# A change to a kernel

A Trainium2 kernel in raw Bass. Each change is traced through the code before it is run; then its result is given, and at the end why.

## The inputs

The reference program's inputs, by name, type and shape:

~~~text
L0_attn_hidden_states: float32 [2, 2048, 256]
L0_attn_Wq: float32 [256, 256]
L0_attn_bq: float32 [256]
L0_attn_Wqa: float32 [256, 16]
L0_attn_bqa: float32 [16]
L0_attn_Wk: float32 [256, 256]
L0_attn_bk: float32 [256]
L0_attn_Wka: float32 [256, 16]
L0_attn_bka: float32 [16]
L0_attn_Wt: float32 [256, 256]
L0_attn_bt: float32 [256]
L0_ffn_norm_weight: float32 [256]
L0_ffn_router_w: float32 [8, 256]
L0_ffn_sw1: float32 [256, 1024]
L0_ffn_sb1: float32 [1024]
L0_ffn_sw2: float32 [1024, 256]
L0_ffn_sb2: float32 [256]
L0_ffn_ew1: float32 [8, 256, 1024]
L0_ffn_eb1: float32 [8, 1024]
L0_ffn_ew2: float32 [8, 1024, 256]
L0_ffn_eb2: float32 [8, 256]
~~~

## The kernel

This version passes the check below. Parts that the changes do not touch are left out, as marked.

~~~python
from contextlib import ExitStack
import numpy as np
import concourse.bass as bass
from concourse import mybir
ALU = mybir.AluOpType
ACT = mybir.ActivationFunctionType
F32 = mybir.dt.float32
I32 = mybir.dt.int32
U32 = mybir.dt.uint32
X = mybir.AxisListType.X
P = 128
D, KD = 256, 2
H, MH = 1024, 8
E = 8
NH = 16
B, S = 2, 2048
T = B * S
NT = T // P
CH = 8
NC = NT // CH
BLK = 256
NB = (2 * T - E) // BLK + E
NBP = NB + 1
SH = S // BLK
W2 = KD * H
WROW = 2 * W2
EPS_LN, EPS_RMS, EPS_W = 1e-5, 1e-8, 1e-6
SCALE = float(D // NH) ** -0.5
MAXT = S * B // BLK
C_ID, C_TRI, C_ONE = 0, P, 2 * P
C_EYE = 3 * P
C_HM = C_EYE + KD * D
C_SEL = C_HM + KD * NH
C_IOTA = C_SEL + 2 * NH
C_SCAN = C_IOTA + NT * E
C_THR = C_SCAN + E * NT
C_BLK = C_THR + E * MAXT
C_HALF = C_BLK + NBP * E
C_ALL = C_HALF + NT
A_WQ, A_WK, A_WT = 0, KD * D, 2 * KD * D
A_WQT, A_WKT = 3 * KD * D, 4 * KD * D
A_WQA = 5 * KD * D
A_WKA = A_WQA + KD * 32
A_BQ = A_WKA + KD * 32
A_BK = A_BQ + KD
A_NW = A_BK + KD
A_RW = A_NW + KD
A_BQA = A_RW + KD * E
A_BKA = A_BQA + 1
A_ALL = A_BKA + 1
def build(nc, x, consts, attn, bt, wpack, b1pack, b2pack, out):
    with ExitStack() as ctx:
        def sb(name, shape, dt=F32):
            return ctx.enter_context(nc.sbuf_tensor(name, shape, dt))
        def ps(name, shape):
            return ctx.enter_context(nc.psum_tensor(name, shape, F32))
        def sem(name):
            return ctx.enter_context(nc.semaphore(name))
        xs = nc.dram_tensor("expert_in", [NB * BLK, D], F32).ap()
        ys = nc.dram_tensor("expert_out", [NB * BLK, D], F32).ap()
        x_sb = sb("x_sb", [P, NT, D])
        z_sb = sb("z_sb", [P, NT, D])
        xT = sb("xT", [P, KD, T])
        cst = sb("cst", [P, C_ALL])
        att = sb("att", [P, A_ALL])
        bt_bc = sb("bt_bc", [P, D])
        cbc = sb("cbc", [P, B, D])
# ... lines 68 to 73 left out
        var = sb("var", [P, NT])
        vare = sb("vare", [P, NT])
        rstd = sb("rstd", [P, NT])
        rr = sb("rr", [P, NT])
        rr2 = sb("rr2", [P, NT])
        rr3 = sb("rr3", [P, NT])
        zscale = sb("zscale", [P, NT])
        aq = sb("aq", [P, KD, 32])
        bk_ = sb("bk_", [P, KD, B * 32])
        gk = sb("gk", [P, KD, B, 32])
        prob = sb("prob", [64, S])
        eT = sb("eT", [P, S // P, B * NH])
        pool_sb = sb("pool_sb", [P, KD, B * NH])
        dtmp = sb("dtmp", [P, KD, B, NH])
        dred = sb("dred", [P, KD, B])
        pq = sb("pq", [P, KD, B])
        pk = sb("pk", [P, KD, B])
        small = sb("small", [64, 8])
        sel = sb("sel", [64, 2 * NH])
        fold = sb("fold", [P, 2, KD, B, D])
        gt, mt = fold[:, 0], fold[:, 1]
        pr = sb("pr", [P, NT, E])
        pr2 = sb("pr2", [P, NT, E])
        ra = sb("ra", [P, NT, E])
        oh1 = sb("oh1", [P, NT, E])
# ... lines 99 to 118 left out
        psT = ps("psT", [P, 2, 512])
        psU = ps("psU", [P, 4, 512])
        psD = ps("psD", [P, 2, 512])
        ident = cst[:, C_ID:C_ID + P]
# ... lines 123 to 126 left out
        wk = att[:, A_WK:A_WK + KD * D].rearrange("p (k n) -> p k n", k=KD)
        wt = att[:, A_WT:A_WT + KD * D].rearrange("p (k n) -> p k n", k=KD)
        wqT = att[:, A_WQT:A_WQT + KD * D].rearrange("p (k n) -> p k n", k=KD)
        wkT = att[:, A_WKT:A_WKT + KD * D].rearrange("p (k n) -> p k n", k=KD)
        wqa = att[:, A_WQA:A_WQA + KD * 32].rearrange("p (k n) -> p k n", k=KD)
        wka = att[:, A_WKA:A_WKA + KD * 32].rearrange("p (k n) -> p k n", k=KD)
        rwT = att[:, A_RW:A_RW + KD * E].rearrange("p (k n) -> p k n", k=KD)
        hm = cst[:, C_HM:C_HM + KD * NH].rearrange("p (k h) -> p k h", k=KD)
        eye = cst[:, C_EYE:C_EYE + KD * D].rearrange("p (k n) -> p k n", k=KD)
        logits = psD[:, 0, 0:NT * E]
        x_rows = x.rearrange("b (t p) d -> p (b t) d", p=P)
        out_rows = out.rearrange("b (t p) d -> p (b t) d", p=P)
        xs_rows = xs.rearrange("(n p) d -> p n d", p=P)
        ys_rows = ys.rearrange("(n p) d -> p n d", p=P)
        xs_zero = xs.rearrange("(p n) d -> p (n d)", p=P)
        ZW = NB * BLK * D // P
# ... lines 143 to 148 left out
        zero_made, zero_filled = sem("zero_made"), sem("zero_filled")
        dve_step, pool_step = sem("dve_step"), sem("pool_step")
        var_ready, rstd_ready = sem("var_ready"), sem("rstd_ready")
        xn_ready, xnT_ps, xnT_ready = sem("xn_ready"), sem("xnT_ps"), sem("xnT_ready")
        fold_ps, fold_sb = sem("fold_ps"), sem("fold_sb")
        score_ps, bias_ready, prob_ready = sem("score_ps"), sem("bias_ready"), sem("prob_ready")
        sel_ready, probT_ps, probT_ready = sem("sel_ready"), sem("probT_ps"), sem("probT_ready")
        pooled_ps, pooled_sb = sem("pooled_ps"), sem("pooled_sb")
        headed_ps, headed_sb = sem("headed_ps"), sem("headed_sb")
        mix_ready, m_ps, m_ready, cbc_ready = sem("mix_ready"), sem("m_ps"), sem("m_ready"), sem("cbc_ready")
        xc_ready, proj_ps, x1_ready = sem("xc_ready"), sem("proj_ps"), sem("x1_ready")
        var2_ready, zscale_ready = sem("var2_ready"), sem("zscale_ready")
        z_ready, zT_ps, zT_ready = sem("z_ready"), sem("zT_ps"), sem("zT_ready")
        logits_ps, el_ready, onehot_ready = sem("logits_ps"), sem("el_ready"), sem("onehot_ready")
        rank_ps, routed = sem("rank_ps"), sem("routed")
        scattered = sem("scattered")
        up_ps, hid_ready, down_done, out_done = sem("up_ps"), sem("hid_ready"), sem("down_done"), sem("out_done")
        blkT_ps, blkT_ready = sem("blkT_ps"), sem("blkT_ready")
        bias_added = sem("bias_added")
        gathered = [sem(f"gathered{r}") for r in range(4)]
# ... lines 169 to 171 left out
        def _(sp):
            for c in range(NC):
                sp.dma_start(x_sb[:, c * CH:(c + 1) * CH, :],
                             x_rows[:, c * CH:(c + 1) * CH, :]).then_inc(x_loaded[c], 16)
            sp.dma_start(w[:, 1, :], wpack[E]).then_inc(w_loaded[1], 16)
            sp.dma_start(b1[:, 1, :], b1pack[E]).then_inc(w_loaded[1], 16)
# ... lines 178 to 185 left out
            def weights(j, s):
                e = sp.value_load(eid[0:1, bass.ds(j, 1)], min_val=0, max_val=E - 1)
                sp.dma_start(w[:, s, :], wpack[bass.ds(e, 1)].rearrange("a p n -> (a p) n")).then_inc(w_loaded[s], 16)
                sp.dma_start(b1[:, s, :], b1pack[bass.ds(e, 1)].rearrange("a p n -> (a p) n")).then_inc(w_loaded[s], 16)
                return e
            def rows(j, s):
                sp.dma_start(xin[:, s, :, :], xs_rows[:, bass.ds(2 * j, 2), :]).then_inc(xin_loaded[s], 16)
            def second_bias(e, s):
                sp.dma_start(b2[:, s, :], b2pack[bass.ds(e, 1), :].to_broadcast([P, D])).then_inc(b2_loaded[s], 16)
            def store(j, s):
                sp.dma_start(ys_rows[:, bass.ds(2 * j, 2), :], yo[:, s, :, :]).then_inc(y_stored[s], 16)
# ... lines 197 to 202 left out
            sp.wait_ge(down_done, SH)
            e1 = weights(1, 1)
            sp.wait_ge(bias_added, SH)
            second_bias(e1, 1)
            def step(j, s):
                sp.wait_ge(down_done, SH - 1 + j)
                e = weights(j, s)
                rows(j, s)
                sp.wait_ge(out_done, SH - 1 + j)
                second_bias(e, s)
                store(j - 2, s)
            with sp.Fori(0, (NB - 3) // 2) as i:
                step(2 * i + 2, 0)
                step(2 * i + 3, 1)
# ... lines 217 to 225 left out
            with sp.Fori(0, SH) as i:
                for b in range(B):
                    sp.wait_ge(combined, 4 * i + 2 * b + 2)
                    sp.dma_start(out_rows[:, bass.ds(2 * i + b * (NT // B), 2), :],
                                 x_sb[:, bass.ds(2 * i + b * (NT // B), 2), :]).then_inc(out_stored, 16)
            sp.wait_ge(out_stored, 16 * 2 * SH)
        @block.gpsimd
        def _(pool):
            nc.gpsimd.memset(hid[:], 0.0).then_inc(zero_made, 1)
            count = [0]
            def link(ins):
                count[0] += 1
                ins.then_inc(pool_step, 1)
                pool.wait_ge(pool_step, count[0])
            half = cst[:, C_HALF:C_HALF + CH]
            pool.wait_ge(cst_loaded, 16)
            for c in range(NC):
                a, z = c * CH, (c + 1) * CH
                pool.wait_ge(var_ready, c + 1)
                nc.gpsimd.tensor_tensor(rstd[:, a:z], vare[:, a:z], half, ALU.pow).then_inc(rstd_ready, 1)
            pool.wait_ge(cbc_ready, 1)
            pool.wait_ge(xn_ready, NT)
            for t in range(NT):
                nc.gpsimd.tensor_tensor(x_sb[:, t, :], x_sb[:, t, :], cbc[:, t // (NT // B), :],
                                        ALU.add).then_inc(xc_ready, 1)
            for c in range(NC):
                a, z = c * CH, (c + 1) * CH
                pool.wait_ge(var2_ready, c + 1)
                link(nc.gpsimd.tensor_tensor(rr[:, a:z], vare[:, a:z], half, ALU.pow))
                link(nc.gpsimd.tensor_tensor(rr2[:, a:z], rr[:, a:z], rr[:, a:z], ALU.mult))
                link(nc.gpsimd.tensor_tensor(rr2[:, a:z], rr2[:, a:z], var[:, a:z], ALU.mult))
                link(nc.gpsimd.tensor_scalar(rr2[:, a:z], rr2[:, a:z], EPS_RMS, None, ALU.add))
                link(nc.gpsimd.tensor_tensor(rr3[:, a:z], rr2[:, a:z], half, ALU.pow))
                nc.gpsimd.tensor_tensor(zscale[:, a:z], rr3[:, a:z], rr[:, a:z], ALU.mult).then_inc(zscale_ready, 1)
            pool.wait_ge(zero_filled, 16 * (-(-ZW // (MH * BLK))))
            pool.wait_ge(routed, 1)
            for t in range(NT):
                for k in range(2):
                    nc.gpsimd.indirect_dma_start(
                        xs, bass.IndirectOffsetOnAxis(pos[:, k, t:t + 1], 0), z_sb[:, t, :], None
                    ).then_inc(scattered, 16)
            pool.wait_ge(y_stored[0], 16 * ((NB + 1) // 2))
            pool.wait_ge(y_stored[1], 16 * (NB // 2))
            for n in range(NT):
                i, q = divmod(n, 4)
                t = 2 * i + q % 2 + (q // 2) * (NT // B)
                if n >= 4:
                    pool.wait_ge(combined, n - 3)
                for k in range(2):
                    nc.gpsimd.indirect_dma_start(
# ... lines 276 to 278 left out
        def _(pe):
            mm = nc.tensor.matmul
            pe.wait_ge(att_loaded, 16)
            pe.wait_ge(cst_loaded, 16)
            for k in range(KD):
                for n in range(KD):
# ... lines 285 to 291 left out
            for q in range(NT // 2):
                pe.wait_ge(xn_ready, 2 * q + 2)
                if q >= 2:
                    pe.wait_ge(xnT_ready, q - 1)
                for tt in range(2):
                    for k in range(KD):
# ... lines 298 to 300 left out
            def scores(lhs):
                for g in range(4):
                    for b in range(B):
                        for k in range(KD):
                            last = mm(psU[32 * b:32 * b + 32, g, :], lhs(k, b),
                                      xT[:, k, b * S + g * 512:b * S + (g + 1) * 512],
                                      start=(k == 0), stop=(k == KD - 1))
                last.then_inc(score_ps, 1)
            def pool_tokens(r):
                pe.wait_ge(prob_ready, r + 1)
                pe.wait_ge(sel_ready, r + 1)
                for i in range(S // P):
                    last = mm(psD[:, 0, 32 * i:32 * i + 32], prob[:, i * P:(i + 1) * P], sel[:, :],
                              start=True, stop=True)
                last.then_inc(probT_ps, 1)
                pe.wait_ge(probT_ready, r + 1)
                for k in range(KD):
                    for b in range(B):
                        o = 128 + k * B * NH + b * NH
                        for i in range(S // P):
                            last = mm(psD[:, 1, o:o + NH], z_sb[:, b * (S // P) + i, k * P:(k + 1) * P],
                                      eT[:, i, b * NH:(b + 1) * NH], start=(i == 0), stop=(i == S // P - 1))
                last.then_inc(pooled_ps, 1)
                pe.wait_ge(pooled_sb, r + 1)
                wmat = (wq, wk)[r]
                for n in range(KD):
                    for k in range(KD):
                        last = mm(psD[:, 1, 256 + 32 * n:288 + 32 * n], wmat[:, k, n * P:(n + 1) * P],
                                  pool_sb[:, k, :], start=(k == 0), stop=(k == KD - 1))
                last.then_inc(headed_ps, 1)
            pe.wait_ge(fold_sb, 1)
            pe.wait_ge(xnT_ready, NT // 2)
            scores(lambda k, b: aq[:, k, :])
            pool_tokens(0)
            pe.wait_ge(headed_sb, 1)
            for k in range(KD):
                for n in range(KD):
                    mm(psD[:, 1, 64 * k:64 * k + 64], wkT[:, n, k * P:(k + 1) * P],
                       gk[:, n, :, :].rearrange("p b h -> p (b h)"), start=(n == 0), stop=(n == KD - 1))
            for b in range(B):
                for n in range(KD):
                    last = mm(psD[32 * b:32 * b + 32, 1, 384:385], gk[:, n, b, :], att[:, A_BK + n:A_BK + n + 1],
                              start=(n == 0), stop=(n == KD - 1))
            last.then_inc(fold_ps, 1)
            pe.wait_ge(fold_sb, 2)
            scores(lambda k, b: bk_[:, k, 32 * b:32 * b + 32])
            pool_tokens(1)
            pe.wait_ge(mix_ready, 1)
            for b in range(B):
                for k in range(KD):
# ... lines 351 to 356 left out
            last.then_inc(m_ps, 1)
            pe.wait_ge(m_ready, 1)
            def project(q):
                if q >= 4:
                    pe.wait_ge(x1_ready, q - 3)
                for tt in range(2):
                    t = 2 * q + tt
                    for k in range(KD):
                        last = mm(psU[:, q % 4, tt * D:(tt + 1) * D], xT[:, k, t * P:(t + 1) * P],
                                  mt[:, k, t // (NT // B), :], start=(k == 0), stop=(k == KD - 1))
                last.then_inc(proj_ps, 1)
            def turn_z(q):
                pe.wait_ge(z_ready, 2 * q + 2)
                if q >= 2:
                    pe.wait_ge(zT_ready, q - 1)
                for tt in range(2):
                    for k in range(KD):
                        last = nc.tensor.transpose(psT[:, q % 2, k * 256 + tt * P:k * 256 + (tt + 1) * P],
                                                   z_sb[:, 2 * q + tt, k * P:(k + 1) * P], ident)
                last.then_inc(zT_ps, 1)
            def router(q):
                pe.wait_ge(zT_ready, q + 1)
                for t in (2 * q, 2 * q + 1):
                    for k in range(KD):
                        last = mm(logits[:, t * E:(t + 1) * E], xT[:, k, t * P:(t + 1) * P], rwT[:, k, :],
                                  start=(k == 0), stop=(k == KD - 1))
                return last
            QC = CH // 2
            for c in range(NC + 1):
                if c < NC:
                    for q in range(c * QC, (c + 1) * QC):
                        project(q)
                if c >= 1:
                    for q in range((c - 1) * QC, c * QC):
                        turn_z(q)
                        if q >= 1:
                            router(q - 1)
            router(NT // 2 - 1).then_inc(logits_ps, 1)
            pe.wait_ge(onehot_ready, 1)
            ohf = oh[:].rearrange("p t e -> p (t e)")
            mm(psT[:, 0, 0:NT * E], tri, ohf, start=True, stop=True)
            mm(psT[:, 0, NT * E:2 * NT * E], ones, ohf, start=True, stop=True).then_inc(rank_ps, 1)
            def up(s, moving):
                for m in range(MH):
                    for k in range(KD):
                        last = mm(psU[:, m // 2, (m % 2) * BLK:(m % 2 + 1) * BLK],
                                  w[:, s, k * H + m * P:k * H + (m + 1) * P], moving(k),
                                  start=(k == 0), stop=(k == KD - 1))
                    if m % 2:
                        last.then_inc(up_ps, 1)
            def down(g, s, bank, first=False):
                if not first:
                    pe.wait_ge(out_done, g - 1)
                for half in range(2):
                    for c in range(MH):
                        if half == 0:
                            pe.wait_ge(hid_ready, g * MH + c + 1)
                        last = mm(psD[:, bank, half * D:(half + 1) * D],
                                  hid[:, c, half * P:(half + 1) * P],
                                  w[:, s, W2 + c * D:W2 + (c + 1) * D], start=(c == 0), stop=(c == MH - 1))
                last.then_inc(down_done, 1)
            def shared(i, g, bank, first=False):
                up(1, lambda k: xT[:, k, bass.ds(i * BLK, BLK)])
                down(g, 1, bank, first)
            pe.wait_ge(w_loaded[1], 32)
            shared(0, 0, 0, True)
            shared(1, 1, 1, True)
# ... lines 424 to 426 left out
            def turn_block(j, s, uses):
                pe.wait_ge(xin_loaded[s], 16 * uses)
                for half in range(2):
                    for k in range(KD):
                        last = nc.tensor.transpose(psT[:, s, k * BLK + half * P:k * BLK + (half + 1) * P],
                                                   xin[:, s, half, k * P:(k + 1) * P], ident)
                last.then_inc(blkT_ps, 1)
            def expert(j, s, uses, next_uses):
                pe.wait_ge(blkT_ready, j + 1)
                pe.wait_ge(w_loaded[s], 32 * uses)
                up(s, lambda k: xt[:, s, k, :])
                if next_uses is not None:
                    turn_block(j + 1, 1 - s, next_uses)
                down(SH + j, s, s)
# ... lines 441 to 444 left out
            expert(NB - 1, 0, NB // 2 + 1, None)
            pe.wait_ge(w_loaded[1], 32 * (NB // 2 + 2))
            with pe.Fori(0, SH // 2) as i:
                shared(2 * i + SH, 2 * i + SH + NB, 1)
                shared(2 * i + SH + 1, 2 * i + SH + NB + 1, 0)
        @block.scalar
        def _(act):
            act.dma_start(att[:, :], attn).then_inc(att_loaded, 16)
            act.dma_start(cst[:, :], consts).then_inc(cst_loaded, 16)
            act.dma_start(bt_bc[:, :], bt.to_broadcast([P, D])).then_inc(bt_loaded, 16)
            copy = ACT.Copy
            for q in range(NT // 2):
                act.wait_ge(xnT_ps, q + 1)
                nc.scalar.activation(xT[:, :, q * 256:(q + 1) * 256],
                                     psT[:, q % 2, :].rearrange("p (k n) -> p k n", k=KD), copy).then_inc(xnT_ready, 1)
            for r in range(2):
                act.wait_ge(bias_ready, r + 1)
                nc.scalar.activation(prob[:, :], psU[0:64, :, :].rearrange("p g n -> p (g n)"), ACT.Exp,
                                     bias=small[:, 4:5], scale=SCALE,
                                     accum_out=small[:, 5:6]).then_inc(prob_ready, 1)
                act.wait_ge(probT_ps, r + 1)
                nc.scalar.activation(eT[:].rearrange("p i h -> p (i h)"), psD[:, 0, :], copy).then_inc(probT_ready, 1)
                act.wait_ge(pooled_ps, r + 1)
                nc.scalar.activation(pool_sb[:].rearrange("p k h -> p (k h)"), psD[:, 1, 128:192],
                                     copy).then_inc(pooled_sb, 1)
            act.wait_ge(m_ps, 1)
            for b in range(B):
                last = nc.scalar.activation(mt[:, :, b, :], psT[:, b, :].rearrange("p (k n) -> p k n", k=KD), copy)
            last.then_inc(m_ready, 1)
            for q in range(NT // 2):
                act.wait_ge(zT_ps, q + 1)
                for k in range(KD):
                    last = nc.scalar.activation(xT[:, k, q * 256:(q + 1) * 256], psT[:, q % 2, k * 256:(k + 1) * 256],
                                                copy, scale=att[:, A_NW + k:A_NW + k + 1])
                last.then_inc(zT_ready, 1)
            act.wait_ge(logits_ps, 1)
            nc.scalar.activation(pr[:].rearrange("p t e -> p (t e)"), logits, ACT.Exp, scale=-1.0).then_inc(el_ready, 1)
            def relus(g, s):
                for m in range(MH):
                    if m % 2 == 0:
                        act.wait_ge(up_ps, g * (MH // 2) + m // 2 + 1)
                    nc.scalar.activation(hid[:, m, :], psU[:, m // 2, (m % 2) * BLK:(m % 2 + 1) * BLK], ACT.Relu,
                                         bias=b1[:, s, m:m + 1]).then_inc(hid_ready, 1)
            def block_rows(j, s):
                act.wait_ge(blkT_ps, j + 1)
                for k in range(KD):
                    last = nc.scalar.activation(xt[:, s, k, :], psT[:, s, k * BLK:(k + 1) * BLK], copy,
                                                scale=att[:, A_NW + k:A_NW + k + 1])
                last.then_inc(blkT_ready, 1)
            act.wait_ge(zero_filled, 16 * (-(-ZW // (MH * BLK))))
            with act.Fori(0, SH) as i:
                relus(i, 1)
# ... lines 497 to 506 left out
        def _(dve):
            count = [0]
            def link(ins):
                count[0] += 1
                ins.then_inc(dve_step, 1)
                dve.wait_ge(dve_step, count[0])
            V = nc.vector
            def moments(c, eps, ready):
                a, z = c * CH, (c + 1) * CH
                st = stats[:, a:z, :]
                V.tensor_tensor(ssum[:, a:z], st[:, :, 1], st[:, :, 4], ALU.add)
                V.tensor_tensor(sm2[:, a:z], st[:, :, 2], st[:, :, 5], ALU.add)
                link(V.tensor_tensor(sdif[:, a:z], st[:, :, 1], st[:, :, 4], ALU.subtract))
                V.tensor_scalar(mean[:, a:z], ssum[:, a:z], 0.5, None, ALU.mult)
                V.tensor_scalar(sm2[:, a:z], sm2[:, a:z], 1.0 / D, None, ALU.mult)
                link(V.scalar_tensor_tensor(sdif[:, a:z], sdif[:, a:z], 0.25, sdif[:, a:z], ALU.mult, ALU.mult))
                link(V.tensor_tensor(var[:, a:z], sdif[:, a:z], sm2[:, a:z], ALU.add))
                V.tensor_scalar(vare[:, a:z], var[:, a:z], eps, None, ALU.add).then_inc(ready, 1)
            def normalise(c):
                dve.wait_ge(rstd_ready, c + 1)
                for t in range(c * CH, (c + 1) * CH):
                    V.tensor_scalar(z_sb[:, t, :], x_sb[:, t, :], mean[:, t:t + 1], rstd[:, t:t + 1],
                                    ALU.subtract, ALU.mult).then_inc(xn_ready, 1)
            for c in range(NC):
                dve.wait_ge(x_loaded[c], 16)
                for t in range(c * CH, (c + 1) * CH):
                    last = V.bn_stats(stats[:, t, :], x_sb[:, t, :])
                link(last)
                moments(c, EPS_LN, var_ready)
                if c >= 1:
                    normalise(c - 1)
            dve.wait_ge(fold_ps, 1)
            V.tensor_copy(aq[:].rearrange("p k h -> p (k h)"), psD[:, 1, 0:64])
            V.tensor_tensor(small[:, 0:1], psD[0:64, 1, 64:65], att[0:64, A_BQA:A_BQA + 1],
                            ALU.add).then_inc(fold_sb, 1)
            normalise(NC - 1)
            dve.wait_ge(bt_loaded, 16)
            for n in range(KD):
                V.tensor_scalar(bqrep[:, n, :], ones, att[:, A_BQ + n:A_BQ + n + 1], None, ALU.mult)
            def softmax(r):
                dve.wait_ge(score_ps, r + 1)
                link(V.tensor_reduce(small[:, 1:2], psU[0:64, :, :].rearrange("p g n -> p (g n)"), X, ALU.max))
                link(V.tensor_tensor(small[:, 2:3], small[:, 1:2], small[:, 0:1], ALU.add))
                link(V.tensor_tensor(small[:, 3:4], small[:, 0:1], small[:, 2:3], ALU.subtract))
                V.tensor_scalar(small[:, 4:5], small[:, 3:4], SCALE, None, ALU.mult).then_inc(bias_ready, 1)
                dve.wait_ge(prob_ready, r + 1)
                link(V.reciprocal(small[:, 6:7], small[:, 5:6]))
                V.tensor_scalar(sel[:, :], cst[0:64, C_SEL:C_SEL + 2 * NH], small[:, 6:7], None,
                                ALU.mult).then_inc(sel_ready, 1)
            def heads(r):
                dve.wait_ge(headed_ps, r + 1)
                for n in range(KD):
                    src = psD[:, 1, 256 + 32 * n:288 + 32 * n].rearrange("p (b h) -> p b h", b=B)
                    last = V.tensor_tensor(dtmp[:, n, :, :], src, hm[:, n:n + 1, :].to_broadcast([P, B, NH]), ALU.mult)
                link(last)
                link(V.tensor_reduce(dred[:], dtmp[:], X, ALU.add))
            softmax(0)
            heads(0)
            for n in range(KD):
                last = V.tensor_scalar(pq[:, n, :], dred[:, n, :], att[:, A_BQ + n:A_BQ + n + 1], None, ALU.add)
            link(last)
            for n in range(KD):
                for b in range(B):
                    last = V.tensor_scalar(gk[:, n, b, :], wka[:, n, :], pq[:, n, b:b + 1], None, ALU.mult)
            last.then_inc(headed_sb, 1)
            dve.wait_ge(fold_ps, 2)
            V.tensor_copy(bk_[:].rearrange("p k h -> p (k h)"), psD[:, 1, 0:128])
            V.tensor_tensor(small[:, 0:1], psD[0:64, 1, 384:385], att[0:64, A_BKA:A_BKA + 1],
                            ALU.add).then_inc(fold_sb, 1)
            dve.wait_ge(fold_sb, 2)
            softmax(1)
            heads(1)
            for n in range(KD):
                last = V.tensor_scalar(dred[:, n, :], dred[:, n, :], att[:, A_BK + n:A_BK + n + 1], None, ALU.add)
# ... lines 581 to 586 left out
            last.then_inc(mix_ready, 1)
            dve.wait_ge(m_ps, 1)
            for b in range(B):
                last = V.tensor_tensor(cbc[:, b, :], psD[:, 1, b * D:(b + 1) * D], bt_bc[:, :], ALU.add)
            last.then_inc(cbc_ready, 1)
            QC = CH // 2
            for c in range(NC + 1):
                if c < NC:
                    for q in range(c * QC, (c + 1) * QC):
                        dve.wait_ge(proj_ps, q + 1)
                        dve.wait_ge(xc_ready, 2 * q + 2)
                        pair = x_sb[:, 2 * q:2 * q + 2, :]
                        V.tensor_tensor(pair, psU[:, q % 4, :].rearrange("p (t n) -> p t n", t=2), pair,
                                        ALU.add).then_inc(x1_ready, 1)
                        dve.wait_ge(x1_ready, q + 1)
                        for t in (2 * q, 2 * q + 1):
                            last = V.bn_stats(stats[:, t, :], x_sb[:, t, :])
                    link(last)
                    moments(c, EPS_LN, var2_ready)
                if c >= 1:
                    dve.wait_ge(zscale_ready, c)
                    for t in range((c - 1) * CH, c * CH):
                        V.tensor_scalar(z_sb[:, t, :], x_sb[:, t, :], mean[:, t:t + 1], zscale[:, t:t + 1],
                                        ALU.subtract, ALU.mult).then_inc(z_ready, 1)
            def over_e(ap):
                return ap.rearrange("p (t o) -> p t o", o=1).to_broadcast([P, NT, E])
            def flat(tensor):
                return tensor[:].rearrange("p t e -> p (t e)")
            dve.wait_ge(el_ready, 1)
            link(V.tensor_scalar(flat(pr), flat(pr), 1.0, None, ALU.add))
            link(V.reciprocal(flat(pr), flat(pr)))
            def best(src, row, onehot):
                link(V.tensor_reduce(top[:, row, :], src[:], X, ALU.max))
                link(V.tensor_tensor(ra[:], src[:], over_e(top[:, row, :]), ALU.is_equal))
                link(V.scalar_tensor_tensor(flat(ra), flat(ra), -float(E), iota.rearrange("p t e -> p (t e)"),
                                            ALU.mult, ALU.add))
                link(V.tensor_reduce(top[:, row + 1, :], ra[:], X, ALU.min))
                link(V.tensor_scalar(top[:, row + 1, :], top[:, row + 1, :], float(E), None, ALU.add))
                link(V.tensor_tensor(onehot[:], iota, over_e(top[:, row + 1, :]), ALU.is_equal))
# ... lines 626 to 633 left out
            link(V.tensor_tensor(top[:, 7, :], top[:, 2, :], top[:, 5, :], ALU.mult))
            dve.wait_ge(rank_ps, 1)
            link(V.tensor_copy(tot[:], psT[:, 0, NT * E:2 * NT * E].rearrange("p (t e) -> p e t", e=E)))
            link(V.tensor_tensor_scan(inc[:].rearrange("p e t -> p (e t)"), cst[:, C_SCAN:C_SCAN + E * NT],
# ... lines 638 to 657 left out
            def shared_out(i, g, bank, base):
                dve.wait_ge(down_done, g + 1)
                pair = x_sb[:, bass.ds(2 * i + base, 2), :]
                V.tensor_tensor(pair, psD[:, bank, :].rearrange("p (t n) -> p t n", t=2), pair,
                                ALU.add).then_inc(out_done, 1)
                dve.wait_ge(out_done, g + 1)
                return V.tensor_tensor(pair, pair, b2[:, 1:2, :].to_broadcast([P, 2, D]), ALU.add)
# ... lines 665 to 668 left out
            def expert_out(j, s, stored, loads):
                dve.wait_ge(down_done, SH + j + 1)
                if stored is not None:
                    dve.wait_ge(y_stored[s], 16 * stored)
                dve.wait_ge(b2_loaded[s], 16 * loads)
                V.tensor_tensor(yo[:, s, :, :], psD[:, s, :].rearrange("p (t n) -> p t n", t=2),
                                b2[:, s:s + 1, :].to_broadcast([P, 2, D]), ALU.add).then_inc(out_done, 1)
# ... lines 676 to 681 left out
            def combine(t, q, i, n):
                dve.wait_ge(gathered[q], 32 * i + 32)
                row = x_sb[:, bass.ds(t, 1), :].rearrange("p a d -> p (a d)")
                link_c(V.scalar_tensor_tensor(row, ring[:, q, 0, :], top[:, 6, bass.ds(t, 1)], row,
                                              ALU.mult, ALU.add), n)
                V.scalar_tensor_tensor(row, ring[:, q, 1, :], top[:, 7, bass.ds(t, 1)], row,
                                       ALU.mult, ALU.add).then_inc(combined, 1)
            base = count[0]
            def link_c(ins, n):
                ins.then_inc(dve_step, 1)
                dve.wait_ge(dve_step, base + n + 1)
            dve.wait_ge(b2_loaded[1], 16 * (NB // 2 + 2))
            with dve.Fori(0, SH // 2) as ii:
                for h in range(2):
# ... lines 696 to 701 left out
def constants():
    c = np.zeros((P, C_ALL), np.float32)
    p = np.arange(P)
    c[:, C_ID:C_ID + P] = np.eye(P)
    c[:, C_TRI:C_TRI + P] = p[:, None] < p[None, :]
    c[:, C_ONE:C_ONE + P] = 1
    c[:, C_EYE:C_EYE + KD * D] = np.eye(D).reshape(KD, P, D).transpose(1, 0, 2).reshape(P, KD * D)
    feature = np.arange(KD)[None, :, None] * P + p[:, None, None]
    c[:, C_HM:C_HM + KD * NH] = (feature // (D // NH) == np.arange(NH)).reshape(P, KD * NH)
    for b in range(B):
        for h in range(NH):
            c[32 * b + h, C_SEL + NH * b + h] = 1
    c[:, C_IOTA:C_IOTA + NT * E] = np.tile(np.arange(E), NT)
    c[:, C_SCAN:C_SCAN + E * NT] = np.tile(np.arange(NT) > 0, E)
    c[:, C_THR:C_THR + E * MAXT] = np.tile(np.arange(MAXT) * BLK, E)
    c[:, C_BLK:C_BLK + NBP * E] = np.repeat(np.arange(NBP), E)
    c[:, C_HALF:C_HALF + NT] = -0.5
    return c
def rows_first(m):
    return np.ascontiguousarray(m.reshape(KD, P, -1).transpose(1, 0, 2).reshape(P, -1))
def kernel(**inputs):
# ... lines 723 to 725 left out
    A, F = "L0_attn_", "L0_ffn_"
    heads = lambda m: np.concatenate([m, np.zeros((D, 32 - NH), np.float32)], 1)
    head_bias = lambda v: np.concatenate([v, np.zeros(16, np.float32)] * 2 + [np.zeros(64, np.float32)])[:, None]
    attn = np.concatenate([
        rows_first(a[A + "Wq"]), rows_first(a[A + "Wk"]), rows_first(a[A + "Wt"]),
        rows_first(a[A + "Wq"].T), rows_first(a[A + "Wk"].T),
        rows_first(heads(a[A + "Wqa"])), rows_first(heads(a[A + "Wka"])),
        rows_first(a[A + "bq"]), rows_first(a[A + "bk"]), rows_first(a[F + "norm_weight"]),
        rows_first(a[F + "router_w"].T), head_bias(a[A + "bqa"]), head_bias(a[A + "bka"])], 1)
    w1 = np.concatenate([a[F + "ew1"], a[F + "sw1"][None]])
    w2 = np.concatenate([a[F + "ew2"], a[F + "sw2"][None]])
    w1 = w1.reshape(E + 1, KD, P, H).transpose(0, 2, 1, 3).reshape(E + 1, P, W2)
    w2 = w2.reshape(E + 1, MH, P, D).transpose(0, 2, 1, 3).reshape(E + 1, P, W2)
    arrays = {
        "x": a[A + "hidden_states"],
# ... lines 741 to 749 left out
    for name, v in arrays.items():
        v = np.ascontiguousarray(v)
        feeds["in_" + name] = v
        args.append(nc.dram_tensor("in_" + name, v.shape, mybir.dt.from_np(v.dtype), kind="ExternalInput").ap())
    out = nc.dram_tensor("out", (B, S, D), F32, kind="ExternalOutput").ap()
# ... lines 755 to 757 left out
~~~

## The check

Each version is built for the chip and then run in the instruction-level simulator with its race detector on. The run must end, and the outputs must be finite and agree with the reference within bounds. A version can fail by a data race, a semaphore race, a deadlock, NaN or inf, wrong values, a read of memory that it has not written, or a refusal by the build. The simulator fills memory that was never written with NaN and refuses most reads of bytes that still belong to an earlier tile. The race detector takes semaphore waits and drains, with what follows from them, as order. Queue order serves between TensorE's matmuls and transposes, except in the row-tile case below; on another engine it does not order a compute instruction's write after an earlier compute instruction's read, whatever the distance. It also counts as data races, when nothing orders them, two engines on one PSUM bank and 32-partition quadrant, reads included; two matmuls from different row tiles of one tiling mode into one bank and quadrant; and two Pool instructions in which different Q7 cores both read or both write the same 16 partitions, the cores being counted from each operand's start partition. A wait on an engine's compute instruction covers its earlier compute instructions. Most reads of SBUF or PSUM bytes last written under another tensor's name are refused, padding included.

## Change 1, to the kernel above

~~~diff
--- before.py
+++ after.py
@@ -30,8 +30,7 @@
 C_ID, C_TRI, C_ONE = 0, P, 2 * P
 C_EYE = 3 * P
 C_HM = C_EYE + KD * D
-C_SEL = C_HM + KD * NH
-C_IOTA = C_SEL + 2 * NH
+C_IOTA = C_HM + KD * NH
 C_SCAN = C_IOTA + NT * E
 C_THR = C_SCAN + E * NT
 C_BLK = C_THR + E * MAXT
@@ -45,7 +44,7 @@
 A_BK = A_BQ + KD
 A_NW = A_BK + KD
 A_RW = A_NW + KD
-A_BQA = A_RW + KD * E
+A_BQA = A_RW + KD * 32
 A_BKA = A_BQA + 1
 A_ALL = A_BKA + 1
 def build(nc, x, consts, attn, bt, wpack, b1pack, b2pack, out):
@@ -89,7 +88,7 @@
         pq = sb("pq", [P, KD, B])
         pk = sb("pk", [P, KD, B])
         small = sb("small", [64, 8])
-        sel = sb("sel", [64, 2 * NH])
+        pooled = sb("pooled", [64, D])
         fold = sb("fold", [P, 2, KD, B, D])
         gt, mt = fold[:, 0], fold[:, 1]
         pr = sb("pr", [P, NT, E])
@@ -130,10 +129,10 @@
         wkT = att[:, A_WKT:A_WKT + KD * D].rearrange("p (k n) -> p k n", k=KD)
         wqa = att[:, A_WQA:A_WQA + KD * 32].rearrange("p (k n) -> p k n", k=KD)
         wka = att[:, A_WKA:A_WKA + KD * 32].rearrange("p (k n) -> p k n", k=KD)
-        rwT = att[:, A_RW:A_RW + KD * E].rearrange("p (k n) -> p k n", k=KD)
+        rwT = att[:, A_RW:A_RW + KD * 32].rearrange("p (k n) -> p k n", k=KD)
         hm = cst[:, C_HM:C_HM + KD * NH].rearrange("p (k h) -> p k h", k=KD)
         eye = cst[:, C_EYE:C_EYE + KD * D].rearrange("p (k n) -> p k n", k=KD)
-        logits = psD[:, 0, 0:NT * E]
+        lgT = w[:, 0, 0:1024].rearrange("p (r n) -> p r n", r=2)
         x_rows = x.rearrange("b (t p) d -> p (b t) d", p=P)
         out_rows = out.rearrange("b (t p) d -> p (b t) d", p=P)
         xs_rows = xs.rearrange("(n p) d -> p n d", p=P)
@@ -152,13 +151,15 @@
         xn_ready, xnT_ps, xnT_ready = sem("xn_ready"), sem("xnT_ps"), sem("xnT_ready")
         fold_ps, fold_sb = sem("fold_ps"), sem("fold_sb")
         score_ps, bias_ready, prob_ready = sem("score_ps"), sem("bias_ready"), sem("prob_ready")
-        sel_ready, probT_ps, probT_ready = sem("sel_ready"), sem("probT_ps"), sem("probT_ready")
+        pooled_div, pooledT_ps = sem("pooled_div"), sem("pooledT_ps")
+        rsum_ready, probT_ps, probT_ready = sem("rsum_ready"), sem("probT_ps"), sem("probT_ready")
         pooled_ps, pooled_sb = sem("pooled_ps"), sem("pooled_sb")
         headed_ps, headed_sb = sem("headed_ps"), sem("headed_sb")
         mix_ready, m_ps, m_ready, cbc_ready = sem("mix_ready"), sem("m_ps"), sem("m_ready"), sem("cbc_ready")
         xc_ready, proj_ps, x1_ready = sem("xc_ready"), sem("proj_ps"), sem("x1_ready")
         var2_ready, zscale_ready = sem("var2_ready"), sem("zscale_ready")
         z_ready, zT_ps, zT_ready = sem("z_ready"), sem("zT_ps"), sem("zT_ready")
+        logits_sb, lgT_ps = sem("logits_sb"), sem("lgT_ps")
         logits_ps, el_ready, onehot_ready = sem("logits_ps"), sem("el_ready"), sem("onehot_ready")
         rank_ps, routed = sem("rank_ps"), sem("routed")
         scattered = sem("scattered")
@@ -206,8 +207,8 @@
             second_bias(e1, 1)
             def step(j, s):
                 sp.wait_ge(down_done, SH - 1 + j)
+                rows(j, s)
                 e = weights(j, s)
-                rows(j, s)
                 sp.wait_ge(out_done, SH - 1 + j)
                 second_bias(e, s)
                 store(j - 2, s)
@@ -245,18 +246,21 @@
                 nc.gpsimd.tensor_tensor(rstd[:, a:z], vare[:, a:z], half, ALU.pow).then_inc(rstd_ready, 1)
             pool.wait_ge(cbc_ready, 1)
             pool.wait_ge(xn_ready, NT)
-            for t in range(NT):
-                nc.gpsimd.tensor_tensor(x_sb[:, t, :], x_sb[:, t, :], cbc[:, t // (NT // B), :],
-                                        ALU.add).then_inc(xc_ready, 1)
-            for c in range(NC):
-                a, z = c * CH, (c + 1) * CH
-                pool.wait_ge(var2_ready, c + 1)
-                link(nc.gpsimd.tensor_tensor(rr[:, a:z], vare[:, a:z], half, ALU.pow))
-                link(nc.gpsimd.tensor_tensor(rr2[:, a:z], rr[:, a:z], rr[:, a:z], ALU.mult))
-                link(nc.gpsimd.tensor_tensor(rr2[:, a:z], rr2[:, a:z], var[:, a:z], ALU.mult))
-                link(nc.gpsimd.tensor_scalar(rr2[:, a:z], rr2[:, a:z], EPS_RMS, None, ALU.add))
-                link(nc.gpsimd.tensor_tensor(rr3[:, a:z], rr2[:, a:z], half, ALU.pow))
-                nc.gpsimd.tensor_tensor(zscale[:, a:z], rr3[:, a:z], rr[:, a:z], ALU.mult).then_inc(zscale_ready, 1)
+            for c in range(NC + 1):
+                if c < NC:
+                    for t in range(c * CH, (c + 1) * CH):
+                        nc.gpsimd.tensor_tensor(x_sb[:, t, :], x_sb[:, t, :], cbc[:, t // (NT // B), :],
+                                                ALU.add).then_inc(xc_ready, 1)
+                if c >= 1:
+                    a, z = (c - 1) * CH, c * CH
+                    pool.wait_ge(var2_ready, c)
+                    link(nc.gpsimd.tensor_tensor(rr[:, a:z], vare[:, a:z], half, ALU.pow))
+                    link(nc.gpsimd.tensor_tensor(rr2[:, a:z], rr[:, a:z], rr[:, a:z], ALU.mult))
+                    link(nc.gpsimd.tensor_tensor(rr2[:, a:z], rr2[:, a:z], var[:, a:z], ALU.mult))
+                    link(nc.gpsimd.tensor_scalar(rr2[:, a:z], rr2[:, a:z], EPS_RMS, None, ALU.add))
+                    link(nc.gpsimd.tensor_tensor(rr3[:, a:z], rr2[:, a:z], half, ALU.pow))
+                    nc.gpsimd.tensor_tensor(zscale[:, a:z], rr3[:, a:z], rr[:, a:z],
+                                            ALU.mult).then_inc(zscale_ready, 1)
             pool.wait_ge(zero_filled, 16 * (-(-ZW // (MH * BLK))))
             pool.wait_ge(routed, 1)
             for t in range(NT):
@@ -308,24 +312,28 @@
                 last.then_inc(score_ps, 1)
             def pool_tokens(r):
                 pe.wait_ge(prob_ready, r + 1)
-                pe.wait_ge(sel_ready, r + 1)
                 for i in range(S // P):
-                    last = mm(psD[:, 0, 32 * i:32 * i + 32], prob[:, i * P:(i + 1) * P], sel[:, :],
-                              start=True, stop=True)
+                    last = nc.tensor.transpose(psT[:, i // 8, (i % 8) * 64:(i % 8 + 1) * 64],
+                                               prob[:, i * P:(i + 1) * P], ident[0:64, 0:64])
                 last.then_inc(probT_ps, 1)
                 pe.wait_ge(probT_ready, r + 1)
+                for b in range(B):
+                    for i in range(S // P):
+                        last = mm(psD[32 * b:32 * b + NH, 1, 128:128 + D], eT[:, i, b * NH:(b + 1) * NH],
+                                  z_sb[:, b * (S // P) + i, :], start=(i == 0), stop=(i == S // P - 1))
+                last.then_inc(pooled_ps, 1)
+                pe.wait_ge(pooled_div, r + 1)
                 for k in range(KD):
                     for b in range(B):
-                        o = 128 + k * B * NH + b * NH
-                        for i in range(S // P):
-                            last = mm(psD[:, 1, o:o + NH], z_sb[:, b * (S // P) + i, k * P:(k + 1) * P],
-                                      eT[:, i, b * NH:(b + 1) * NH], start=(i == 0), stop=(i == S // P - 1))
-                last.then_inc(pooled_ps, 1)
+                        last = nc.tensor.transpose(psT[:, 0, (k * B + b) * NH:(k * B + b + 1) * NH],
+                                                   pooled[32 * b:32 * b + NH, k * P:(k + 1) * P],
+                                                   ident[32 * b:32 * b + NH, 32 * b:32 * b + NH])
+                last.then_inc(pooledT_ps, 1)
                 pe.wait_ge(pooled_sb, r + 1)
                 wmat = (wq, wk)[r]
                 for n in range(KD):
                     for k in range(KD):
-                        last = mm(psD[:, 1, 256 + 32 * n:288 + 32 * n], wmat[:, k, n * P:(n + 1) * P],
+                        last = mm(psD[:, 1, 384 + 32 * n:416 + 32 * n], wmat[:, k, n * P:(n + 1) * P],
                                   pool_sb[:, k, :], start=(k == 0), stop=(k == KD - 1))
                 last.then_inc(headed_ps, 1)
             pe.wait_ge(fold_sb, 1)
@@ -339,7 +347,7 @@
                        gk[:, n, :, :].rearrange("p b h -> p (b h)"), start=(n == 0), stop=(n == KD - 1))
             for b in range(B):
                 for n in range(KD):
-                    last = mm(psD[32 * b:32 * b + 32, 1, 384:385], gk[:, n, b, :], att[:, A_BK + n:A_BK + n + 1],
+                    last = mm(psD[32 * b:32 * b + 32, 1, 448:449], gk[:, n, b, :], att[:, A_BK + n:A_BK + n + 1],
                               start=(n == 0), stop=(n == KD - 1))
             last.then_inc(fold_ps, 1)
             pe.wait_ge(fold_sb, 2)
@@ -374,13 +382,14 @@
                         last = nc.tensor.transpose(psT[:, q % 2, k * 256 + tt * P:k * 256 + (tt + 1) * P],
                                                    z_sb[:, 2 * q + tt, k * P:(k + 1) * P], ident)
                 last.then_inc(zT_ps, 1)
-            def router(q):
-                pe.wait_ge(zT_ready, q + 1)
-                for t in (2 * q, 2 * q + 1):
-                    for k in range(KD):
-                        last = mm(logits[:, t * E:(t + 1) * E], xT[:, k, t * P:(t + 1) * P], rwT[:, k, :],
-                                  start=(k == 0), stop=(k == KD - 1))
-                return last
+            def router(g):
+                pe.wait_ge(zT_ready, 2 * g + 2)
+                o = 32 * (g % 4)
+                for k in range(KD):
+                    last = mm(psD[o:o + 32, g // 4, :], rwT[:, k, :], xT[:, k, g * 512:(g + 1) * 512],
+                              start=(k == 0), stop=(k == KD - 1))
+                if g % 4 == 3:
+                    last.then_inc(logits_ps, 1)
             QC = CH // 2
             for c in range(NC + 1):
                 if c < NC:
@@ -389,9 +398,15 @@
                 if c >= 1:
                     for q in range((c - 1) * QC, c * QC):
                         turn_z(q)
-                        if q >= 1:
-                            router(q - 1)
-            router(NT // 2 - 1).then_inc(logits_ps, 1)
+                    if c == 1:
+                        pe.wait_ge(cbc_ready, 1)
+                    router(2 * c - 2)
+                    router(2 * c - 1)
+            for r in range(2):
+                pe.wait_ge(logits_sb, r + 1)
+                for i in range(4):
+                    last = nc.tensor.transpose(psT[:, r, i * P:(i + 1) * P], lgT[:, r, i * P:(i + 1) * P], ident)
+                last.then_inc(lgT_ps, 1)
             pe.wait_ge(onehot_ready, 1)
             ohf = oh[:].rearrange("p t e -> p (t e)")
             mm(psT[:, 0, 0:NT * E], tri, ohf, start=True, stop=True)
@@ -463,9 +478,17 @@
                                      bias=small[:, 4:5], scale=SCALE,
                                      accum_out=small[:, 5:6]).then_inc(prob_ready, 1)
                 act.wait_ge(probT_ps, r + 1)
-                nc.scalar.activation(eT[:].rearrange("p i h -> p (i h)"), psD[:, 0, :], copy).then_inc(probT_ready, 1)
+                nc.scalar.activation(
+                    eT[:].rearrange("p i (b h) -> p i b h", b=B),
+                    psT[:].rearrange("p a (i b h) -> p (a i) b h", b=B, h=32)[:, :, :, 0:NH], copy).then_inc(probT_ready, 1)
                 act.wait_ge(pooled_ps, r + 1)
-                nc.scalar.activation(pool_sb[:].rearrange("p k h -> p (k h)"), psD[:, 1, 128:192],
+                act.wait_ge(rsum_ready, r + 1)
+                for b in range(B):
+                    own = slice(32 * b, 32 * b + NH)
+                    last = nc.scalar.activation(pooled[own, :], psD[own, 1, 128:128 + D], copy, scale=small[own, 6:7])
+                last.then_inc(pooled_div, 1)
+                act.wait_ge(pooledT_ps, r + 1)
+                nc.scalar.activation(pool_sb[:].rearrange("p k h -> p (k h)"), psT[:, 0, 0:KD * B * NH],
                                      copy).then_inc(pooled_sb, 1)
             act.wait_ge(m_ps, 1)
             for b in range(B):
@@ -477,8 +500,16 @@
                     last = nc.scalar.activation(xT[:, k, q * 256:(q + 1) * 256], psT[:, q % 2, k * 256:(k + 1) * 256],
                                                 copy, scale=att[:, A_NW + k:A_NW + k + 1])
                 last.then_inc(zT_ready, 1)
-            act.wait_ge(logits_ps, 1)
-            nc.scalar.activation(pr[:].rearrange("p t e -> p (t e)"), logits, ACT.Exp, scale=-1.0).then_inc(el_ready, 1)
+                if q % 8 == 7 and q > 8 or q == 11:
+                    r = q // 8 if q % 8 == 7 else 0
+                    act.wait_ge(logits_ps, r + 1)
+                    nc.scalar.activation(lgT[:, r, :], psD[:, r, :], copy).then_inc(logits_sb, 1)
+            for r in range(2):
+                act.wait_ge(lgT_ps, r + 1)
+                nc.scalar.activation(
+                    pr[:, r * 16:(r + 1) * 16, :].rearrange("p (g i) e -> p i g e", g=4),
+                    psT[:, r, :].rearrange("p (i g e) -> p i g e", i=4, g=4)[:, :, :, 0:E],
+                    ACT.Exp, scale=-1.0).then_inc(el_ready, 1)
             def relus(g, s):
                 for m in range(MH):
                     if m % 2 == 0:
@@ -550,13 +581,11 @@
                 link(V.tensor_tensor(small[:, 3:4], small[:, 0:1], small[:, 2:3], ALU.subtract))
                 V.tensor_scalar(small[:, 4:5], small[:, 3:4], SCALE, None, ALU.mult).then_inc(bias_ready, 1)
                 dve.wait_ge(prob_ready, r + 1)
-                link(V.reciprocal(small[:, 6:7], small[:, 5:6]))
-                V.tensor_scalar(sel[:, :], cst[0:64, C_SEL:C_SEL + 2 * NH], small[:, 6:7], None,
-                                ALU.mult).then_inc(sel_ready, 1)
+                V.reciprocal(small[:, 6:7], small[:, 5:6]).then_inc(rsum_ready, 1)
             def heads(r):
                 dve.wait_ge(headed_ps, r + 1)
                 for n in range(KD):
-                    src = psD[:, 1, 256 + 32 * n:288 + 32 * n].rearrange("p (b h) -> p b h", b=B)
+                    src = psD[:, 1, 384 + 32 * n:416 + 32 * n].rearrange("p (b h) -> p b h", b=B)
                     last = V.tensor_tensor(dtmp[:, n, :, :], src, hm[:, n:n + 1, :].to_broadcast([P, B, NH]), ALU.mult)
                 link(last)
                 link(V.tensor_reduce(dred[:], dtmp[:], X, ALU.add))
@@ -571,7 +600,7 @@
             last.then_inc(headed_sb, 1)
             dve.wait_ge(fold_ps, 2)
             V.tensor_copy(bk_[:].rearrange("p k h -> p (k h)"), psD[:, 1, 0:128])
-            V.tensor_tensor(small[:, 0:1], psD[0:64, 1, 384:385], att[0:64, A_BKA:A_BKA + 1],
+            V.tensor_tensor(small[:, 0:1], psD[0:64, 1, 448:449], att[0:64, A_BKA:A_BKA + 1],
                             ALU.add).then_inc(fold_sb, 1)
             dve.wait_ge(fold_sb, 2)
             softmax(1)
@@ -612,7 +641,7 @@
                 return ap.rearrange("p (t o) -> p t o", o=1).to_broadcast([P, NT, E])
             def flat(tensor):
                 return tensor[:].rearrange("p t e -> p (t e)")
-            dve.wait_ge(el_ready, 1)
+            dve.wait_ge(el_ready, 2)
             link(V.tensor_scalar(flat(pr), flat(pr), 1.0, None, ALU.add))
             link(V.reciprocal(flat(pr), flat(pr)))
             def best(src, row, onehot):
@@ -708,9 +737,6 @@
     c[:, C_EYE:C_EYE + KD * D] = np.eye(D).reshape(KD, P, D).transpose(1, 0, 2).reshape(P, KD * D)
     feature = np.arange(KD)[None, :, None] * P + p[:, None, None]
     c[:, C_HM:C_HM + KD * NH] = (feature // (D // NH) == np.arange(NH)).reshape(P, KD * NH)
-    for b in range(B):
-        for h in range(NH):
-            c[32 * b + h, C_SEL + NH * b + h] = 1
     c[:, C_IOTA:C_IOTA + NT * E] = np.tile(np.arange(E), NT)
     c[:, C_SCAN:C_SCAN + E * NT] = np.tile(np.arange(NT) > 0, E)
     c[:, C_THR:C_THR + E * MAXT] = np.tile(np.arange(MAXT) * BLK, E)
@@ -731,7 +757,7 @@
         rows_first(a[A + "Wq"].T), rows_first(a[A + "Wk"].T),
         rows_first(heads(a[A + "Wqa"])), rows_first(heads(a[A + "Wka"])),
         rows_first(a[A + "bq"]), rows_first(a[A + "bk"]), rows_first(a[F + "norm_weight"]),
-        rows_first(a[F + "router_w"].T), head_bias(a[A + "bqa"]), head_bias(a[A + "bka"])], 1)
+        rows_first(np.concatenate([a[F + "router_w"].T, np.zeros((D, 32 - E), np.float32)], 1)), head_bias(a[A + "bqa"]), head_bias(a[A + "bka"])], 1)
     w1 = np.concatenate([a[F + "ew1"], a[F + "sw1"][None]])
     w2 = np.concatenate([a[F + "ew2"], a[F + "sw2"][None]])
     w1 = w1.reshape(E + 1, KD, P, H).transpose(0, 2, 1, 3).reshape(E + 1, P, W2)
~~~

### Trace

1. Hunks in order.
 - Constants: `C_SEL` goes, `C_IOTA` moves down; the router block of `att` grows to `KD * 32`; `constants()` and the `attn` packing follow.
 - Buffers: `sel` becomes `pooled` [64, 256]; `logits` becomes `lgT`, a view of `w[:, 0, 0:1024]`.
 - Semaphores: `sel_ready` goes; `pooled_div`, `pooledT_ps`, `rsum_ready`, `logits_sb` and `lgT_ps` come.
 - SP: `rows` before `weights` in `step`.
 - Pool: the adds of `cbc` and the `zscale` chains are interleaved by chunk.
 - PE: `pool_tokens` transposes `prob` into psT, pools into psD bank 1, then transposes `pooled` into psT bank 0; `headed` moves to columns 384-447 and the bias column to 448; the router writes quadrants of psD banks 0 and 1, and `lgT` is transposed back.
 - ACT and DVE: matching evacuations, and `el_ready` is waited to 2.

2. Constants. `rows_first` of a [256, 32] matrix gives 64 columns, which is `KD * 32`, so `A_BQA` lands on `head_bias(bqa)`. `C_SEL` is no longer read by any printed line. Layout agrees.

3. SP order. Both calls in `step` follow `sp.wait_ge(down_done, SH - 1 + j)`. `down` of block j-2 is after the transposes of that slot on PE, and both DMAs stay behind the same wait. Closed.

4. Pool interleave: can it deadlock? For c=0 Pool adds tiles 0-7. For c=1 it adds tiles 8-15, then waits `var2_ready` 1. DVE in trip 0 needs `xc_ready` up to 8 and gives `var2_ready` 1; in trip 1 it needs 16, already issued, before asking `zscale_ready` 1. In Pool's trip 4 there are only the waits for `var2_ready` 4, which DVE's trip 3 gives. No cycle.

5. Router. For c=1, g=0 and 1 wait `zT_ready` 2 and 4; for c=4, g=7 waits 16. These K=128 matmuls write `psD[o:o + 32, g // 4, :]`, so they differ by column quadrant and all use the full row range. Does bank 1 collide with DVE's `cbc` read? `pe.wait_ge(cbc_ready, 1)` stands before the first router call. ACT at q=11 waits `logits_ps` 1, raised by g=3 at c=2, whose need of `zT_ready` 8 is already met; at q=15 it waits 2, from g=7, which needs the 16 just raised. No cycle.

6. `lgT` bytes. ACT writes all 128 partitions under the name `w`, since four quadrants of psD were written, including the zero-padded rows. The loads of `w` slot 0 for experts are partly left out; `weights` takes `e` from `eid`, which the routing produces after `el_ready`. The transposes into psT come after PE passed `zT_ready` 16, so ACT's psT reads are over. Token t = 16r + 4g + i matches the `pr` rearrangement on both sides. DVE waits for both exps. Closed.

7. `pool_tokens`, first part. `prob[:, i * P:(i + 1) * P]` has 64 partitions starting at 0; every trip uses the same rows of the array. i=0 writes psT bank 0 columns 0-63, i=7 columns 448-511, i=8 bank 1, i=15 its last 64. ACT reads 16 of each 32 columns after `probT_ps`. The pooling matmuls are K=128 and write psD partitions 0-15 and 32-47; ACT divides after `pooled_ps` and `rsum_ready`. Exactly those partitions of `pooled` are written, and exactly those are read. No uninitialised read.

8. `pool_tokens`, second part. The operands are `pooled[32 * b:32 * b + NH, k * P:(k + 1) * P]` and `ident[32 * b:32 * b + NH, 32 * b:32 * b + NH]`. The contraction is 16 partitions.
 - k=0, b=0: SBUF partitions 0-15, output psT bank 0, columns 0-15, all 128 partitions.
 - k=0, b=1: SBUF partitions 32-47, output psT bank 0, columns 16-31, all 128 partitions.
 - k=1, b=0 and b=1: the same row starts, columns 32-47 and 48-63.
 The TensorE page of the Trainium skill says the row of the tile position comes from where the operands start in SBUF, in 32-row strips. So b=0 lies in row tile 0 and b=1 in row tile 32, of the same tiling mode.

9. Is anything between the two? Both instructions are issued in the inner loop with no wait; the only increment is `last.then_inc(pooledT_ps, 1)` after all four. Does queue order serve? The PSUM page of the Trainium skill says different row tiles may not access one PSUM bank at the same time, that software must synchronise them, and that two such writes into one bank and quadrant raise a collision or give wrong sums. The columns are disjoint, but the rule goes by bank and quadrant, and both outputs cover all four quadrants of bank 0. The stated check counts this as a data race and excepts row tiles from TensorE queue order. Nothing closes it.

10. Could a different PE matmul in the change share this? The `prob` transposes use a single 64-row tile, and the `lgT` ones all 128 rows. The fault is confined to the `pooled` transposes, and runs twice, for r=0 and r=1.

11. Remaining places. `headed` at 384-447 and the bias at 448 do not overlap the pooled columns 128-383, and DVE reads the moved columns. For r=1 the psT writes of `prob` follow `pooled_sb` 1, so ACT's read of bank 0 is done. `small[:, 6:7]` is rewritten only after `prob_ready` 2, which ACT gives after its divide. Closed.

12. Weighing. The row-tile conflict in psT bank 0 is fixed by the issue order and met in the first `pool_tokens(0)`, ahead of the router and the experts. No build refusal, deadlock or bad read precedes it in the printed lines. The forecast is a data race between the b=0 and b=1 transposes of `pooled`.

Verdict before the run: it fails with a data race (chance of passing: 6 in 100).

### Result

The version failed with a data race.

~~~text
PsumBankConflict: PSUM bank conflict (core 0): PE WRITE(psT) and the earlier PE WRITE(psT) both use PSUM bank 0, partitions 0-31, and nothing orders them: the earlier instruction is PE instruction #137 and engine PE is only synchronized with PE instructions through #136. PSUM collision: two Tensor Engine matmuls from different row tiles (stationary operands at SBUF partitions 0 and 32, tiling mode 32x128) write the same PSUM bank quadrant (partitions 0-127 and 0-127) without ordering. The PE array runs different row tiles of one tiling mode concurrently; on trn2 this is NRT error 1004 (PSUM_COLLISION) at 4 or more fp32 columns per matmul and silently wrong sums at 1-2 columns.
Prior Instruction I-994 :  PE Matmult wait:S[pooled_div]>=1 out=[dt.float32@psT_set:[[1024, 128], [1, 16]]] in=[dt.float32@cst_set:[[1920, 16], [1, 16]], dt.float32@pooled_set:[[256, 16], [1, 128]]] start_tensor_calc=True stop_tensor_calc=True is_transpose=True tile_size=(32, 128) tile_position=(0, 0) 
Current Instruction I-995 :  PE Matmult out=[dt.float32@psT_set+16:[[1024, 128], [1, 16]]] in=[dt.float32@cst_set+61472:[[1920, 16], [1, 16]], dt.float32@pooled_set+8192:[[256, 16], [1, 128]]] start_tensor_calc=True stop_tensor_calc=True is_transpose=True tile_size=(32, 128) tile_position=(32, 0) 
~~~

## Trying a fix

Steps 8 and 9 found it: PE #137 (I-994) is the k=0, b=0 transpose at row tile 0 and I-995 the b=1 one at row tile 32, both in psT bank 0. Each row tile needs its own bank; psT bank 1 is free after probT_ready.

~~~diff
--- before.py
+++ after.py
@@ -326,5 +326,5 @@
                 for k in range(KD):
                     for b in range(B):
-                        last = nc.tensor.transpose(psT[:, 0, (k * B + b) * NH:(k * B + b + 1) * NH],
+                        last = nc.tensor.transpose(psT[:, b, k * NH:(k + 1) * NH],
                                                    pooled[32 * b:32 * b + NH, k * P:(k + 1) * P],
                                                    ident[32 * b:32 * b + NH, 32 * b:32 * b + NH])
@@ -489,5 +489,6 @@
                 last.then_inc(pooled_div, 1)
                 act.wait_ge(pooledT_ps, r + 1)
-                nc.scalar.activation(pool_sb[:].rearrange("p k h -> p (k h)"), psT[:, 0, 0:KD * B * NH],
+                nc.scalar.activation(pool_sb[:].rearrange("p k (b h) -> p b k h", b=B),
+                                     psT[:, :, 0:KD * NH].rearrange("p b (k h) -> p b k h", k=KD),
                                      copy).then_inc(pooled_sb, 1)
             act.wait_ge(m_ps, 1)
~~~

Row tile 0 now writes only psT bank 0 and row tile 32 only bank 1. ACT gathers columns 0-31 of both banks, permuted back to the k, b, h order of pool_sb, after pooledT_ps; pooled_sb guards the next psT writes. The permutation could be wrong only if its strides were, and they agree. A later fault in the router or in left-out lines, hidden so far, is the main risk. Chance of passing: 85 in 100.

The patched version passed the check.

The run confirms that one bank per row tile ends the refused pair in both rounds, and that ACT's permuted read fills `pool_sb` in the right order; the patched version was not run on a chip. It is a cure: no wait was added, and pooling through `pooled` stays. A bank for each row tile is one way and not a need, as the text before the patch has it: waits between the writes of the two row tiles would also order them. It gives up part of psT bank 1 during these transposes, which nothing else holds then. The printed lines show no other place to mend.

## Why change 1 failed

The rule that decides is in the PSUM page of the Trainium skill: different row tiles of one tiling mode may not write one bank and quadrant unsynchronised, and disjoint columns do not help. Before the change the pooling matmuls contracted over all 128 partitions, so there was one row tile and TensorE queue order served. A chip would be harmed too: at 16 fp32 columns per transpose, the page gives error 1004 (not run here).

The trace in hindsight. The forecast was right. Steps 8 and 9 decided it, and the run failed in the first round, as step 12 said.

Step 3 is false, harmlessly, in "both DMAs": `weights` starts two and `rows` one, so three stay behind that wait.

Step 4 is false, harmlessly, in "In Pool's trip 4 there are only the waits for `var2_ready` 4": that trip has one such wait, and its five `link` calls also wait on `pool_step`, which Pool itself raises.

Step 5 is false, harmlessly, in "they differ by column quadrant": there are eight groups and four quadrants, and groups `g` and `g + 4` share a quadrant and differ by bank.

Step 6 leans on partly omitted loads of `w` slot 0. The passing run of the patched version settles that doubt for the simulator, and bears out that steps 4 and 5 find no cycle, since those lines are unchanged there.

To carry over. Where matmuls or transposes have operands that start at different 32-partition offsets, check that no two row tiles of one tiling mode write the same PSUM bank and quadrant with only queue order between them, even at disjoint columns.
